# A change to a kernel

A Trainium2 kernel in raw Bass. Each change is traced through the code before it is run; then its result is given, and at the end why.

## The inputs

From the reference program:

~~~python
kernel_name = 'mk_gnn_preln_d4_gnn_r32_f04e7c'
~~~

The reference program's inputs, by name, type and shape:

~~~text
x: float32 [3125, 256]
src: int32 [50000]
dst: int32 [50000]
edge_attr_64: float32 [50000, 64]
edge_type_8: int32 [50000]
edge_weight: float32 [50000]
L0_gnn_weight: float32 [8, 256, 256]
L0_gnn_h_bias: float32 [256]
L0_gnn_loop_weight: float32 [256, 256]
L1_gnn_W1_self: float32 [256, 512]
L1_gnn_W1_neigh: float32 [256, 512]
L1_gnn_b1: float32 [512]
L1_gnn_W2_pool: float32 [512, 512]
L1_gnn_b2_pool: float32 [512]
L1_gnn_W2_self: float32 [512, 512]
L1_gnn_W2_neigh: float32 [512, 512]
L1_gnn_b2: float32 [512]
L1_gnn_W3_neigh: float32 [512, 512]
L1_gnn_b3: float32 [512]
L1_gnn_W4_self: float32 [512, 512]
L1_gnn_W4_neigh: float32 [512, 512]
L1_gnn_b4: float32 [512]
L1_gnn_W_fc: float32 [512, 256]
L1_gnn_b_fc: float32 [256]
L2_gnn_weight: float32 [256, 256]
L3_gnn_weight: float32 [320, 256]
L3_gnn_bias: float32 [256]
~~~

## The kernel

This version passes the check below. Parts that the changes do not touch are left out, as marked.

~~~python
from contextlib import ExitStack
import numpy as np
import concourse.bass as bass
from concourse import mybir
F32 = mybir.dt.float32
BF16 = mybir.dt.bfloat16
I32 = mybir.dt.int32
ALU = mybir.AluOpType
ACT = mybir.ActivationFunctionType
P = 128
UN = 5
def build_gnn(nc, x_in, src_in, dst_in, attr_in, type_in, weight_in,
# ... lines 13 to 15 left out
    N, D = x_in.shape
    (E,) = src_in.shape
    R = w0_in.shape[0]
    HID = w1s_in.shape[1]
    DE = attr_in.shape[1]
    T = 5 * (-(-N // (P * 5)))
    NP = T * P
    TI = T // UN
# ... lines 24 to 28 left out
    SPW = 32
    GB = 8
    ROUNDS = 2 * GB * (-(-(E // P + T) // (2 * GB)))
    RI = ROUNDS // (2 * GB)
# ... lines 33 to 35 left out
    RC = ROUNDS + CAP
    EP = max(p for p in range(1, P + 1) if E % p == 0)
    EC = E // EP
    HC = 40
# ... lines 40 to 44 left out
    KD, KH = D // P, HID // P
    HALVES = [(0, (T + 1) // 2), ((T + 1) // 2, T)]
    HW = HALVES[0][1] * P
    GATHERED = (0, 2, 5)
    PASS = {1: 0, "3b": 1, "3a": 2, 4: 3, 6: 4}
    BLOCKS = 2 * T
    NB = 4
# ... lines 52 to 54 left out
    with ExitStack() as ctx:
        def sb(name, shape, dt=F32):
            return ctx.enter_context(nc.sbuf_tensor(name, shape, dt))
        def sem(name):
            return ctx.enter_context(nc.semaphore(name))
        def sems(prefix, names):
            return {n: sem(f"{prefix}_{n}") for n in names.split()}
# ... lines 62 to 71 left out
        table_y = dram("table_y", [NP + 1, HID])
# ... lines 73 to 81 left out
        H = sb("H", [P, T, HID])
        G = sb("G", [P, GB, HID])
        attr_sum = sb("attr_sum", [P, T, DE])
        idx = sb("idx", [P, 2, RC], I32)
        wt = sb("wt", [P, RC])
        round_tile = sb("round_tile", [1, RC], I32)
        wreg = sb("wreg", [P, 3 * KH * HID])
        tile_in = sb("tile_in", [P, 2, HID])
# ... lines 90 to 95 left out
        row_sum = sb("row_sum", [P, T])
        neg_mean = sb("neg_mean", [P, T])
# ... lines 98 to 103 left out
        win_at = sb("win_at", [P, T], I32)
        attr_at = sb("attr_at", [P, T], I32)
        attr_lo = sb("attr_lo", [P, T])
        attr_hi = sb("attr_hi", [P, T])
        attr_atf = sb("attr_atf", [P, T])
        attr_last = sb("attr_last", [P, T])
        ones_row = sb("ones_row", [1, P])
        rdeg = sb("rdeg", [P, T])
        rdeg1 = sb("rdeg1", [P, T])
# ... lines 113 to 119 stand in the diff
        part_f = sb("part_f", [P, 1])
        ident = sb("ident", [P, P])
        small = sb("small", [P, 8, T])
        ends = sb("ends", [1, T], I32)
        small_i = sb("small_i", [P, 4, T + 1], I32)
        first_recs = sb("first_recs", [P, T, 3], I32)
# ... lines 126 to 149 left out
        ps_o = [ctx.enter_context(nc.psum_tensor(f"ps_o{i}", [P, HID], F32)) for i in range(5)]
        ps_m = ctx.enter_context(nc.psum_tensor("ps_m", [P, HID], F32))
        acc512 = acc[:, :].rearrange("p (t f) -> p t f", t=T)
        acc256 = acc[:, 0:T * D].rearrange("p (t f) -> p t f", t=T)
# ... lines 154 to 160 left out
        w_hp, w_y, w_v = fold
# ... lines 162 to 165 left out
        UPPER = T * D
# ... lines 167 to 186 left out
        def attr_win(t):
            at = KH * HID * (1 + t % 2)
# ... lines 189 to 216 left out
        def rest(n, i):
            at = (9600 if n in ("3a", "3b") else UPPER + UPPER // 2) + (i % 2) * UN * D
# ... lines 219 to 232 left out
        win_in = [sem(f"win_in{i}") for i in range(TI)]
        spb = sems("spb", "run dve window stored")
        ea = sems("ea", "in0 in1 step sum dve load window")
        fo = sems("fo", "turned lhs done out left right bias bcol")
        made = "in turned lhs mm"
        ab = sems("ab", "hot mm copied stored0 stored1")
        ds = sems("ds", "bias part1 rest part2 part3 used mm out rows sent")
        block_in = [sem(f"block_in{b}") for b in range(NB)]
        ranked = [sem(f"ranked{b}") for b in range(NB)]
        L = {"t0": sems("t0", f"{made} out kept sent0 sent1"), "tm": sems("tm", "kept"),
             "thp": sems("thp", f"{made} out"), "tv": sems("tv", f"{made} out"),
             "t2": sems("t2", f"in added moments centred turned lhs mm out"),
             "t3": sems("t3", "kept"), "ro": sems("ro", "turned lhs mm made out")}
# ... lines 246 to 252 stand in the diff
        dve_chain = sem("dve_chain")
        act_chain = sem("act_chain")
        ln_var = sem("ln_var")
        ln_std = sem("ln_std")
        ln_ready = sem("ln_ready")
        whole = sem("whole")
        PER_PASS = GB + ROUNDS
# ... lines 260 to 279 left out
        class Chain:
            def __init__(self, eng, s):
                self.eng, self.sem, self.base, self.n = eng, s, 0, 0
            def __call__(self, ins):
                ins.then_inc(self.sem, 1)
                self.n += 1
            def sync(self):
                self.eng.wait_ge(self.sem, self.base + self.n)
            def link(self, ins):
                self(ins)
                self.sync()
        def w(eng, s, v):
            if not isinstance(v, int) or v > 0:
                eng.wait_ge(s, v)
        def apart(eng):
            eng.nop(nofuse=True)
        def loop(eng, n, body, chain=None, first=0, head=1, tail=0):
            start = chain.n if chain else 0
            for i in range(first, first + head):
                body(i)
            done = chain.n if chain else 0
            per = (done - start) // head if chain else 0
            at = first + head
            if n - tail > at:
                with eng.Fori(at, n - tail) as i:
                    if chain:
                        chain.base, chain.n = (i - at) * per + done, 0
                    body(i)
                    if chain:
                        assert chain.n == per
                if chain:
                    chain.base, chain.n = 0, done + (n - tail - at) * per
            for i in range(n - tail, n):
                body(i)
# ... lines 314 to 319 left out
        def with_next(now, ahead=None, before=None):
            def body(i):
                for u in range(UN):
                    more = not is_last(i, u)
                    j, v = following(i, u)
                    if before and more:
                        before(j, v)
                    if ahead and more and v:
                        ahead(j, v)
                    now(i, u)
                    if ahead and more and not v:
                        ahead(j, v)
            return body
        def slot_sent(eng, ph, i, u):
            if not (isinstance(i, int) and i == 0):
                eng.wait_ge(sent[u], 16 * (SENDERS.index(ph) * TI + i))
# ... lines 336 to 339 left out
        def block_free(eng, k):
            if k % T == T - 1:
                eng.wait_ge(ds["mm"], k // BLOCKS * T + HALVES[k % BLOCKS // T][1])
# ... lines 343 to 352 left out
        def _(sp):
            for a, v in enumerate((dst_in, src_in, type_in)):
                sp.dma_start(edge_i[:, a, :], v.rearrange("(p c) -> p c", p=EP)).then_inc(ld["edges"], 16)
# ... lines 356 to 358 left out
            sp.dma_start(x[:, 0:FT, :], x_in[0:FT * P, :].rearrange("(t p) f -> p t f", p=P)).then_inc(ld["x"], 16)
            sp.wait_ge(ld["zero_x"], 1)
            sp.dma_start(x[0:N - FT * P, FT, :], x_in[FT * P:N, :]).then_inc(ld["x"], 16)
# ... lines 362 to 364 left out
            sp.dma_start(loopw, loop_in.rearrange("(k p) n -> p k n", p=P)).then_inc(ld["w0"], 16)
            sp.dma_start(biasA[:, 0:D], b0_in.rearrange("(a n) -> a n", a=1).to_broadcast([P, D]))\
                .then_inc(ld["w0"], 16)
            sp.wait_ge(pr["const"], 8)
            for table, width in ((table0, R * D), (table_h, D), (table_hp, HID), (table_y, HID),
                                 (table_g, D), (table_2, D), (table_3, D)):
                sp.dma_start(table[NP:NP + 1, :], zeros[0:1, 0:width]).then_inc(ld["zero"], 16)
            sp.dma_start(edge_rec[3 * E:3 * (E + CAP)].rearrange("(a n) -> a n", a=1),
                         zeros[0:1, 0:3 * CAP].bitcast(I32)).then_inc(ld["zero"], 16)
            sp.wait_ge(pr["hot"], 3)
            sp.dma_start(edge_rec[0:3 * E].rearrange("(p c) -> p c", p=EP), edge3.bitcast(I32)).then_inc(ld["zero"], 16)
            sp.wait_ge(pr["key"], 1)
            sp.dma_start(key_dram[:].rearrange("(h l) -> h l", l=P), hist[:, 4, :]).then_inc(ld["keys"], 16)
            sp.wait_ge(ld["keys"], 16)
            sp.dma_start(key_row, key_dram[:].rearrange("(a n) -> a n", a=1).to_broadcast([P, NP]))\
                .then_inc(ld["keys"], 16)
            sp.wait_ge(pr["placed"], 16 * T)
            sp.dma_start(recs[:, :, :], node_rec[:, :].rearrange("(t p) c -> p t c", p=P)).then_inc(ld["nodes"], 16)
            sp.dma_start(first_recs[:, :, :], node_rec[:, :].rearrange("(t p) c -> p t c", p=P)[0:1, :, :].to_broadcast([P, T, 3]))\
# ... lines 384 to 399 stand in the diff
                    sp.wait_ge(block_in[k % NB], 16 * (k // NB + 1))
                    sp.dma_start(adj_ranked[k // T][k % T * P:(k % T + 1) * P, :], adj_in[k % NB][:, 0:(z - a) * P])\
                        .then_inc(ranked[k % NB], 16)
            def adj_blocks(n):
                for b in range(NB):
                    sp.wait_ge(ranked[b], 16 * len(range(b, BLOCKS, NB)))
                sp.wait_ge(acc_done, (3 if n == 6 else 2) * PER_PASS)
                for hb, (a, z) in enumerate(HALVES):
                    for t in range(T):
                        k = PASS[n] * BLOCKS + hb * T + t
                        block_free(sp, k - NB)
                        sp.dma_start(adj_in[k % NB][:, 0:(z - a) * P], adj_ranked[hb][t * P:(t + 1) * P, :])\
                            .then_inc(ranked[k % NB], 16)
# ... lines 413 to 419 stand in the diff
                    rank_blocks()
                if n == 2:
                    sp.wait_ge(L["thp"]["mm"], T)
                    sp.dma_start(wl2[:, :, :], wl2_in.rearrange("(k p) n -> p k n", p=P)).then_inc(ld["l3"], 16)
                    sp.dma_start(wl3[:, 0:KD, :], wl3_in[0:D, :].rearrange("(k p) n -> p k n", p=P)).then_inc(ld["l3"], 16)
                    sp.dma_start(wl3[0:DE, KD, :], wl3_in[D:D + DE, :]).then_inc(ld["l3"], 16)
                    sp.dma_start(biasC[:, 0:D], bl3_in.rearrange("(a n) -> a n", a=1).to_broadcast([P, D]))\
# ... lines 427 to 431 left out
        def _(po):
# ... lines 433 to 435 left out
            po.memset(ident[:, :], 0.0).then_inc(pr["const"], 1)
# ... lines 437 to 440 left out
            po.affine_select(out=ident[:, :], in_=ident[:, :], compare_op=ALU.not_equal, fill=1.0,
# ... lines 442 to 445 left out
            for t in range(T):
                po.indirect_dma_start(out=node_rec[:, :], out_offset=bass.IndirectOffsetOnAxis(ap=pos_i[:, t:t + 1], axis=0),
                                      in_=node_rec_s[:, t, :], in_offset=None).then_inc(pr["placed"], 16)
            po.wait_ge(pr["nodes"], 1)
# ... lines 450 to 456 stand in the diff
            for t in range(T):
                po.wait_ge(L["t0"]["kept"], t + 1)
                po.indirect_dma_start(out=table_x[:, :], out_offset=bass.IndirectOffsetOnAxis(ap=pos_i[:, t:t + 1], axis=0),
                                      in_=x[:, t, :], in_offset=None).then_inc(pr["x"], 16)
            po.wait_ge(pr["flat"], TI)
            q_total = po.value_load(small_i[0:1, 3, 0:1], min_val=0, max_val=SPILLS)
            with po.If(q_total):
                with po.Fori(0, T) as t:
                    n = po.value_load(small_i[0:1, 1, bass.ds(t, 1)], min_val=0, max_val=SPILLS)
                    first = po.value_load(small_i[0:1, 2, bass.ds(t, 1)], min_val=0, max_val=SPILLS)
                    with po.If(n):
                        with po.Fori(0, n) as j:
                            q = nc.s_assert_within(po.snap(first + j), 0, SPILLS - 1, skip_runtime_bounds_check_because="the windows counted by this program are below their bound")
                            po.wait_ge(spb["dve"], 1 + SPB_PER * q + SPB_AT)
                            apart(po)
                            po.indirect_dma_start(out=sp_win[:, :], out_offset=None, in_=rec_row,
                                                  in_offset=bass.IndirectOffsetOnAxis(ap=sp_at[:, :], axis=1))\
                                .then_inc(spb["window"], 16)
                            po.wait_ge(spb["dve"], 1 + SPB_PER * q + SPB_PER)
# ... lines 476 to 486 stand in the diff
                k = hb * T + t
                a, z = HALVES[hb]
                if k >= NB:
                    block_free(po, k - NB)
                    po.wait_ge(ranked[k % NB], 16 * (k // NB))
                po.indirect_dma_start(out=adj_in[k % NB][:, 0:(z - a) * P], out_offset=None, in_=adj[hb][:, :],
                                      in_offset=bass.IndirectOffsetOnAxis(ap=node_of[:, t:t + 1], axis=0))\
                    .then_inc(block_in[k % NB], 16)
            def spilled_rows(n, table, width):
                S = SPL[n]
                with po.If(q_total):
                    if n in PASS:
# ... lines 499 to 501 left out
                        else:
                            po.wait_ge(ds["rows"], k * T)
                        for t in range(T):
                            po.indirect_dma_start(out=table, out_offset=bass.IndirectOffsetOnAxis(ap=node_of[:, t:t + 1], axis=0),
                                                  in_=H[:, t, 0:D], in_offset=None).then_inc(ds["sent"], 16)
                        po.wait_ge(ds["sent"], 16 * T * (k + 1))
                    with po.Fori(0, q_total) as q:
# ... lines 509 to 511 left out
                        with po.Fori(0, SPW) as j:
                            po.wait_ge(S["dve"], (q * SPW + j) * 2 + 2)
                            apart(po)
                            po.indirect_dma_start(out=sp_row[:, 0:width], out_offset=None, in_=table,
                                                  in_offset=bass.IndirectOffsetOnAxis(ap=sp_idx[:, :], axis=0))\
                                .then_inc(S["row"], 16)
                        po.wait_ge(S["dve"], (q + 1) * (2 * SPW) + 1)
                        apart(po)
# ... lines 520 to 539 stand in the diff
                    with po.Fori(0, q_total) as q:
                        po.wait_ge(ea["dve"], q * EA_PER + 1)
                        po.dma_start(sp_rec[:, :], spill[bass.ds(q, 1), :, :].rearrange("q p c -> p (q c)"))\
                            .then_inc(ea["load"], 16)
                        po.wait_ge(ea["dve"], q * EA_PER + 1 + EA_AT)
                        apart(po)
                        po.indirect_dma_start(out=sp_attr, out_offset=None, in_=attr_row,
                                              in_offset=bass.IndirectOffsetOnAxis(ap=sp_at[:, :], axis=1))\
                            .then_inc(ea["window"], 16)
            po.wait_ge(L["t0"]["sent0"], 16 * (UN + (T - UN) // 2))
            po.wait_ge(L["t0"]["sent1"], 16 * ((T - UN) // 2))
            gathers(0, table0[:, :].rearrange("n (r f) -> (n r) f", r=R), D)
            def out_degrees(tiles):
                for t in tiles:
                    po.indirect_dma_start(out=outdeg[:, t:t + 1], out_offset=None, in_=out_dram[:].rearrange("(n a) -> n a", a=1),
                                          in_offset=bass.IndirectOffsetOnAxis(ap=node_of[:, t:t + 1], axis=0))\
                        .then_inc(pr["out_in"], 16)
            def attributes(t):
                if t:
                    po.wait_ge(ea["sum"], max(t - 1, 1))
                po.indirect_dma_start(out=attr_win(t), out_offset=None, in_=attr_row,
                                      in_offset=bass.IndirectOffsetOnAxis(ap=attr_at[:, t:t + 1], axis=1))\
# ... lines 562 to 564 left out
            po.wait_ge(ab["stored0"], 16 * ((T + 1) // 2))
            po.wait_ge(ab["stored1"], 16 * (T // 2))
            po.wait_ge(acc_done, PER_PASS)
            for hb in range(2):
                for t in range(T):
                    adj_block(hb, t)
            spilled_rows(1, table_h[:, :], D)
# ... lines 572 to 578 stand in the diff
            spilled_rows(4, table_g[:, :], D)
            scatter("t2", table_2[:, :], lambda t: H[:, t, 0:D])
            out_degrees(range(2 * T // 3, T))
            gathers(5, table_2[:, :], D)
            spill_attributes()
            po.wait_ge(acc_done, 3 * PER_PASS)
            spilled_rows(6, table_3[:, :], D)
            scatter("ro", out, lambda t: acc256[:, t, :], bounds_check=N - 1, oob_is_err=False)
        @block.scalar
        def _(act):
# ... lines 589 to 592 left out
            def tile_turned(i, u, per=1):
                T_, s = i * UN + u, u % 2
                w(act, S["mm"], (T_ + 1 - lag(u)) * per)
                act.wait_ge(S["turned"], T_ + 1)
                act.activation(tile_T[:, s, :], ps_T[s][:, :], ACT.Copy).then_inc(S["lhs"], 1)
            def folded_in(n, tile):
# ... lines 599 to 605 stand in the diff
                with act.If(act_q_total):
                    act.wait_ge(whole, n + 1)
            roots(0)
            S = L["t0"]
            act.wait_ge(ln_ready, 1)
            def go_in(t, s, ago=2):
                w(act, S["turned"], t + 1 - ago)
                apart(act)
                act.activation(tile_in[:, s, 0:D], x[:, t, :], ACT.Relu, bias=nmr[:, bass.ds(t, 1)],
                               scale=rstd[:, bass.ds(t, 1)]).then_inc(S["in"], 1)
            def turned0(t, s, ago=2):
                w(act, S["mm"], (t + 1 - ago) * 5)
                act.wait_ge(S["turned"], t + 1)
                act.activation(tile_T[:, s, 0:D], ps_T[s][:, 0:D], ACT.Copy).then_inc(S["lhs"], 1)
            def rows_out(t, s, used):
                w(act, S[f"sent{s}"], used * 16)
                for c in range(4):
                    act.wait_ge(S["mm"], t * 5 + c + 1)
                    act.activation(stage[:, s, c * HID:(c + 1) * HID], ps_o[c][:, :], ACT.Copy).then_inc(S["out"], 1)
                act.wait_ge(S["mm"], t * 5 + 5)
                apart(act)
                act.activation(x[:, t, :], ps_o[4][:, 0:D], ACT.Copy).then_inc(S["kept"], 1)
                act.wait_ge(S["out"], t * 4 + 4)
                apart(act)
                act.dma_start(table0[bass.ds(t * P, P), :], stage[:, s, :]).then_inc(S[f"sent{s}"], 16)
# ... lines 631 to 653 left out
            for j, (t, half, window) in enumerate(STEPS):
# ... lines 655 to 665 left out
                if half:
                    hb = 0 if t < HALVES[0][1] else 1
                    at = (t - HALVES[hb][0]) * P
# ... lines 669 to 674 left out
            for a, v in enumerate((b1_in, b2_in, b3_in, b4_in)):
                act.dma_start(f_bcol[:, a, :], v.rearrange("(k p) -> p k", p=P), allow_slow_non_contiguous=True).then_inc(fo["bias"], 16)
            act.dma_start(f_row[0:1, 0, 0:D], bfc_in.rearrange("(a n) -> a n", a=1)).then_inc(fo["bias"], 16)
            act.dma_start(f_row[0:1, 1, :], bp_in.rearrange("(a n) -> a n", a=1)).then_inc(fo["bias"], 16)
            turned, done = 0, 0
            for n, (v, outs) in enumerate(FOLD):
                rows = v.shape[0]
                if n:
                    act.wait_ge(fo["turned"], turned)
                act.dma_start(f_left[:, 0:rows // P, :], v.rearrange("(m p) k -> p m k", p=P)).then_inc(fo["left"], 16)
                for k in range(KH):
# ... lines 686 to 688 left out
                    act.activation(f_leftT[:, k, 0:rows], ps_T[k % 2][:, 0:rows], ACT.Copy).then_inc(fo["lhs"], 1)
                    turned += 1
                for (_, dest, lo, width) in outs:
                    for m in range(rows // P):
                        done += 1
                        act.wait_ge(fo["done"], done)
                        act.activation(dest[:, m, lo:lo + width], ps_o[m][:, 0:width], ACT.Copy).then_inc(fo["out"], 1)
                if n in FOLD_BIAS:
# ... lines 697 to 699 left out
                    act.wait_ge(fo["bias"], 16 * 6)
# ... lines 701 to 706 left out
                    for dest in dests:
                        done += 1
                        act.wait_ge(fo["done"], done)
                        act.activation(dest[:, :], ps_m[:, :], ACT.Copy).then_inc(fo["out"], 1)
# ... lines 711 to 714 left out
            def rows_h(i):
                for u in range(UN):
                    T_ = i * UN + u
                    act.activation(H[:, T_, 0:D], x[:, T_, :], ACT.Relu, bias=nmr[:, T_:T_ + 1],
                                   scale=rstd[:, T_:T_ + 1]).then_inc(S["kept"], 1)
            def split(n, ready):
                d = PASS[n] * TI
                def second(i):
                    act.wait_ge(ds["rest"], d + i + 1)
                    act.activation(part(n, 1, slice(i * UN, (i + 1) * UN)), rest(n, i), ACT.Copy).then_inc(ds["part2"], 1)
                for i in range(TI):
                    ready(i)
                    some = slice(i * UN, (i + 1) * UN)
                    act.activation(part(n, 0, some), rows_of(n, some), ACT.Copy).then_inc(ds["part1"], 1)
# ... lines 729 to 731 left out
            def rows_h_kept(i):
                rows_h(i)
                act.wait_ge(L["tm"]["kept"], (i + 1) * UN)
# ... lines 735 to 742 left out
            def pool_turned(t):
                act.wait_ge(S["turned"], t + 1)
                act.activation(H[:, t, :], ps_T[t % 2][:, :], ACT.Copy).then_inc(S["lhs"], 1)
            def pool_out(t):
                act.wait_ge(S["mm"], t + 1)
                act.activation(acc512[:, POOL_AT[t], :], ps_o[t % 4][:, :], ACT.Relu).then_inc(S["out"], 1)
# ... lines 749 to 754 left out
                if t + 2 < T:
                    pool_in(t + 2)
                pool_out(t)
            S = L["tv"]
# ... lines 759 to 773 stand in the diff
            split("3a", lambda i: None)
            act.wait_ge(ds["mm"], T * (PASS["3a"] + 1))
            split(4, lambda i: act.wait_ge(ds["rows"], (i + 1) * UN))
            S = L["t2"]
            def evacuated2(t):
                act.wait_ge(S["mm"], t + 1)
                act.wait_ge(ln_ready, 3 + t)
                act.activation(H[:, t, 0:D], product_bank(t)[:, 0:D], ACT.Identity, scale=rstd[:, t:t + 1])\
                    .then_inc(S["out"], 1)
            for t in range(T):
# ... lines 784 to 787 left out
                act.activation(tile_T[:, t % 2, 0:D], turning_bank(t)[:, 0:D], ACT.Copy).then_inc(S["lhs"], 1)
# ... lines 789 to 791 left out
                    evacuated2(t)
            act.wait_ge(pr["norm"], 1)
            act.activation(normtmp[:, :, :], normtmp[:, :, :], ACT.Sqrt).then_inc(pr["norm"], 1)
            spilled(5)
# ... lines 796 to 817 stand in the diff
            for t in range(T):
                w(act, S["mm"], t - 1)
                act.wait_ge(S["turned"], t + 1)
                act.activation(tile_T[:, t % 2, 0:D], turning_bank(t)[:, 0:D], ACT.Copy).then_inc(S["lhs"], 1)
                act.activation(tile_T[0:DE, t % 2, D:D + P], turning_bank(t)[0:DE, D:D + P], ACT.Copy).then_inc(S["lhs"], 1)
        @block.tensor
        def _(pe):
            pe.wait_ge(pr["const"], 8)
            def turn(S, T_, s, widths, n_in=1):
                pe.wait_ge(S["in"], (T_ + 1) * n_in)
# ... lines 828 to 840 left out
            def multiply0(t, s):
# ... lines 842 to 851 left out
                pe.matmul(ps_o[4][:, 0:D], ident[:, :], x[:, t, :], start=False, stop=True).then_inc(S["mm"], 1)
# ... lines 853 to 875 left out
            pe.wait_ge(S["kept"], T)
# ... lines 877 to 899 left out
            for n, (v, outs) in enumerate(FOLD):
                rows = v.shape[0]
# ... lines 902 to 947 left out
            def pool():
# ... lines 949 to 958 left out
                pe.wait_ge(ds["bias"], 1)
                for t in range(T):
# ... lines 961 to 966 left out
                    for k in range(KH):
                        mm = pe.matmul(bank[:, :], H[:, t, k * P:(k + 1) * P], w_hp[:, k, :], start=False, stop=k == KH - 1)
                    mm.then_inc(S["mm"], 1)
                pe.wait_ge(S["out"], T)
            def pooled_and_y():
                S = L["tv"]
                def tile(i, u):
                    T_, s = i * UN + u, u % 2
# ... lines 975 to 981 stand in the diff
                    for k in range(KH):
                        mm = pe.matmul(ps_o[u][:, :], tile_T[:, s, k * P:(k + 1) * P], w_v[:, k, :], start=False, stop=k == KH - 1)
                    mm.then_inc(S["mm"], 1)
                for t in range(T):
                    tile(t // UN, t % UN)
                pe.wait_ge(S["out"], T)
            def product(ph, widths, weights, wide, lhs_per=1, n_in=1, row=None, add=None, free="out", ahead=True):
                S = L[ph]
# ... lines 990 to 992 left out
                def multiply(i, u):
                    T_, s = i * UN + u, u % 2
                    pe.wait_ge(S["lhs"], (T_ + 1) * lhs_per)
# ... lines 996 to 1037 left out
            def dense(n, after=None):
                d = PASS[n]
                for hb, (a, z) in enumerate(HALVES):
                    for s in range(T):
                        k = d * BLOCKS + hb * T + s
                        if hb == 0 and s % UN == 0:
                            pe.wait_ge(ds["part3"], d * TI + s // UN + 1)
                        pe.wait_ge((block_in if k < BLOCKS else ranked)[k % NB], 16 * (k // NB + 1))
# ... lines 1046 to 1082 left out
            dense(4, after_dense(L["t2"], PASS[4], turn2, multiply2))
            pe.wait_ge(L["t2"]["out"], T)
            def add_to_x(i, u):
                S = L["t2"]
# ... lines 1087 to 1094 stand in the diff
                w(pe, S["lhs"], 2 * free)
                for k in range(KD):
                    pe.transpose(bank[:, k * P:(k + 1) * P], acc256[:, t, k * P:(k + 1) * P], ident[:, :])
                return pe.transpose(bank[0:DE, D:D + P], attr_sum[:, t, :], ident[:, :])
            def multiply6(t, bank, free):
                S = L["ro"]
                pe.wait_ge(S["lhs"], 2 * (t + 1))
                w(pe, S["made"], free)
                for k, wide in enumerate([P] * KD + [DE]):
# ... lines 1104 to 1108 left out
        def _(ve):
# ... lines 1110 to 1113 left out
            ch(ve.tensor_copy(iota_f[:, :], iota_i[:, :]))
            ch(ve.tensor_copy(part_f[:, :], part_i[:, :]))
            ch(ve.tensor_copy(iota_b, iota_i[:, :]))
            ch(ve.memset(idx[:, 0, :], ZROW))
            ch(ve.memset(idx[:, 1, :], ZROW * R))
# ... lines 1119 to 1125 stand in the diff
            ch(ve.tensor_scalar(attr_last[:, :], cap_of[:, :], -1.0, float(E), ALU.mult, ALU.add))
            ch.link(ve.tensor_scalar(part_q[:, 0:1], part_i[:, :], 5, None, ALU.logical_shift_right))
            ch(ve.tensor_copy(part_qf[:, :], part_q[:, 0:1]))
            ve.wait_ge(ld["edges"], 64)
            for a in range(2):
# ... lines 1131 to 1137 left out
            ve.scalar_tensor_tensor(out=e3i[:, :, 1], in0=edge_i[:, 1, :], scalar=float(R), in1=edge_i[:, 2, :],
                                    op0=ALU.mult, op1=ALU.add).then_inc(pr["hot"], 1)
            ve.tensor_copy(e3[:, :, 2], edge_i[:, 3, :].bitcast(F32)).then_inc(pr["hot"], 1)
            def layer_norm(n):
# ... lines 1142 to 1152 left out
                ve.scalar_tensor_tensor(out=nmr[:, :], in0=mv[:, :, 0], scalar=-1.0, in1=rstd[:, :],
                                        op0=ALU.mult, op1=ALU.mult).then_inc(ln_ready, 1)
# ... lines 1155 to 1157 left out
            ve.tensor_scalar(loopw, loopw, HALF, None, ALU.mult).then_inc(ld["loopw"], 1)
            def hot(a, step, s):
                at = bass.ds(step * HC, HC)
# ... lines 1161 to 1190 left out
            for t in range(T):
                ch.link(ve.tensor_scalar(cmp_out, key_row, cols[:, 2, t:t + 1], None, ALU.is_gt, ALU.add,
                                         accum_out=pos_f[:, t:t + 1]))
# ... lines 1194 to 1202 left out
            ve.tensor_scalar(win_at[:, :], recs[:, :, 2], 3.0, None, ALU.mult).then_inc(pr["nodes"], 1)
            ch(ve.memset(small[:, 0, :], 1.0))
            ch(ve.tensor_copy(small[:, 6, :], first_recs[:, :, 1]))
            ch.link(ve.tensor_copy(top_deg[:, :], top_recs[:, :, 1]))
# ... lines 1207 to 1213 stand in the diff
            ch.link(ve.tensor_tensor(caps[:, :], caps[:, :], cap_of[:, :], ALU.min))
            ch(ve.tensor_tensor(degc[:, :], degf[:, :], caps[:, :], ALU.min))
            ch.link(ve.tensor_tensor(small[:, 7, :], small[:, 6, :], caps[:, :], ALU.subtract))
            ch.link(ve.tensor_scalar(small_i[:, 3, 0:T], small[:, 7, :], 0.0, float(SPW - 1), ALU.max, ALU.add))
            ch.link(ve.tensor_scalar(small_i[:, 1, 0:T], small_i[:, 3, 0:T], 5, None, ALU.logical_shift_right))
            ch.link(ve.tensor_copy(small[:, 4, :], small_i[:, 1, 0:T]))
            ch.link(ve.tensor_tensor_scan(small[:, 5, :], small[:, 0, :], small[:, 4, :], 0.0, ALU.mult, ALU.add))
# ... lines 1221 to 1228 stand in the diff
                some = bass.ds(i * UN, UN)
                rec = win[:, some, :].rearrange("p t (j c) -> p t j c", c=3)
                ch.link(ve.tensor_tensor(flat_in, iota_f[:, 0:CAP].unsqueeze(1).to_broadcast([P, UN, CAP]),
                                         bc(degc[:, some], CAP), ALU.is_lt))
                ch(ve.scalar_tensor_tensor(out=flat_row, in0=rec[:, :, :, 0], scalar=-float(ZROW),
                                           in1=flat_in, op0=ALU.add, op1=ALU.mult))
                ch(ve.scalar_tensor_tensor(out=flat_row0, in0=rec[:, :, :, 1], scalar=-float(ZROW * R),
                                           in1=flat_in, op0=ALU.add, op1=ALU.mult))
                ch.sync()
                ch(ve.tensor_scalar(slots_w[:, some, :], flat_row[:, :, 0:SLOTS], float(ZROW), None, ALU.add))
# ... lines 1239 to 1245 stand in the diff
                    weight = win[:, t, :].bitcast(F32).rearrange("p (j c) -> p j c", c=3)[:, :, 2]
                    ch(ve.tensor_tensor(wt[:, at], weight, flat_in[:, u, :], ALU.mult))
                    ch(ve.tensor_scalar(idx[:, 0, at], flat_row[:, u, :], float(ZROW), None, ALU.add))
                    ch(ve.tensor_scalar(idx[:, 1, at], flat_row0[:, u, :], float(ZROW * R), None, ALU.add))
                    ch(ve.tensor_copy(round_tile[0:1, at], sp_tile[0:1, bass.ds(t, 1)].to_broadcast([1, CAP])))
# ... lines 1251 to 1257 stand in the diff
            with ve.If(q_total):
                with ve.Fori(0, T) as t:
                    run = Chain(ve, spb["run"])
                    run.base = t * 2
                    run(ve.tensor_scalar(sp_run[:, 0:1], startf[:, bass.ds(t, 1)], caps[:, bass.ds(t, 1)], None, ALU.add))
                    run.link(ve.tensor_scalar(sp_run[:, 1:2], degf[:, bass.ds(t, 1)], caps[:, bass.ds(t, 1)], None, ALU.subtract))
                    apart(ve)
                    n = ve.value_load(small_i[0:1, 1, bass.ds(t, 1)], min_val=0, max_val=SPILLS)
# ... lines 1266 to 1300 left out
            def tile_turned(S, wide, last=None):
                def step(i, u):
                    T_, s = i * UN + u, u % 2
                    w(ve, S["mm"], T_ + 1 - lag(u))
                    ve.wait_ge(S["turned"], T_ + 1)
                    ve.tensor_copy(tile_T[:, s, 0:wide], ps_T[s][:, 0:wide]).then_inc(S["lhs"], 1)
                    if last:
                        ve.tensor_copy(tile_T[0:last, s, wide:wide + P], ps_T[s][0:last, wide:wide + P]).then_inc(S["lhs"], 1)
# ... lines 1309 to 1314 left out
            def spilled_rows(n, wide, kind, view):
                S = SPL[n]
                ve.memset(next(marks), 0.0).then_inc(S["dve"], 1)
                with ve.If(q_total):
                    with ve.Fori(0, q_total) as q:
# ... lines 1320 to 1322 left out
                        at = SPW if n == 0 else 0
                        with ve.Fori(0, SPW) as j:
                            m = q * SPW + j
                            ve.wait_ge(S["dve"], m * 2 + 1)
                            ve.tensor_copy(sp_idx[:, :], sp_rec[:, bass.ds(j + at, 1)]).then_inc(S["dve"], 1)
# ... lines 1328 to 1332 left out
            def rounds(n, wide, kind, beside=None, turns=0, between=None):
# ... lines 1334 to 1338 left out
                def body(i):
                    for h in range(2):
                        first = i * 2 * GB + h * GB
                        _, tiles = nc.values_load_multi_w_load_instructions(
                            round_tile[0:1, bass.ds(first, GB)], engines=[ve.engine], min_val=0, max_val=T - 1,
                            skip_runtime_bounds_check_because="the numbers of tiles, written by this program")
                        for u in range(GB):
                            ve.wait_ge(gather_in[h][u], (g * RI + i + 1) * 16)
                            ve.wait_ge(acc_done, first_round(n) + first + u)
                            fold_in(view, tiles[u], gathered(wide, h, u), wt[:, bass.ds(first + u, 1)], kind).then_inc(acc_done, 1)
# ... lines 1349 to 1356 left out
            def split(n):
                d = PASS[n] * TI
                def third(i):
                    ve.wait_ge(ds["part2"], d + i + 1)
                    ve.tensor_tensor(part(n, 2, slice(i * UN, (i + 1) * UN)), rest(n, i),
                                     part(n, 1, slice(i * UN, (i + 1) * UN)), ALU.subtract).then_inc(ds["part3"], 1)
                for i in range(TI):
# ... lines 1364 to 1367 left out
                    ve.tensor_tensor(rest(n, i), rows_of(n, some), part(n, 0, some), ALU.subtract).then_inc(ds["rest"], 1)
# ... lines 1369 to 1371 left out
            def collect(n, each=None, late=False):
                d = PASS[n] * T
                for t in range(T):
# ... lines 1375 to 1378 left out
                    elif n == 4:
                        ve.scalar_tensor_tensor(out=x[:, t, :], in0=dense_out(t), scalar=rdeg[:, t:t + 1], in1=x[:, t, :],
                                                op0=ALU.mult, op1=ALU.add).then_inc(ds["out"], 1)
                    elif n == 6:
                        ve.tensor_tensor(acc256[:, t, :], dense_out(t), acc256[:, t, :], ALU.add).then_inc(ds["out"], 1)
                    else:
                        ve.tensor_copy(acc256[:, t, :], dense_out(t)).then_inc(ds["out"], 1)
# ... lines 1386 to 1398 left out
            def slot_numbers():
                ve.wait_ge(ld["slots"], 64)
                ve.wait_ge(L["t0"]["mm"], 5 * T)
# ... lines 1402 to 1475 left out
            for a, row in enumerate((biasB, biasC)):
                rows = slice(0, 65)
# ... lines 1478 to 1486 left out
            ve.memset(next(marks), 0.0).then_inc(ds["bias"], 1)
            collect(1)
            spilled_rows(1, D, "sum", acc256)
            for u in range(UN):
                ve.wait_ge(sent[u], 16 * TI * (SENDERS.index("thp") + 1))
            rounds(2, HID, "max")
            ve.wait_ge(L["tv"]["in"], T)
            ch.link(ve.tensor_tensor(x[:, :, :], x[:, :, :], biasA[:, 0:D].unsqueeze(1).to_broadcast([P, T, D]), ALU.add))
            split("3b")
            for u in range(UN):
                ve.wait_ge(sent[u], 16 * TI * (SENDERS.index("tv") + 1))
# ... lines 1498 to 1503 left out
            for i in range(TI):
# ... lines 1505 to 1507 left out
                for t in range(i * UN, (i + 1) * UN):
                    ve.scalar_tensor_tensor(out=H[:, t, 0:D], in0=H[:, t, D:2 * D], scalar=rdeg1[:, t:t + 1],
                                            in1=biasA[:, D:2 * D], op0=ALU.mult, op1=ALU.add).then_inc(ds["rows"], 1)
# ... lines 1511 to 1534 left out
            def rows3():
                ve.wait_ge(L["t3"]["kept"], T)
                ve.tensor_scalar(std[:, :], squares[:, :], 1.0 / D, EPS, ALU.mult, ALU.add).then_inc(ln_var, 1)
# ... lines 1538 to 1540 left out
                for t in range(T):
                    ve.tensor_scalar(H[:, t, 0:D], acc256[:, t, :], rstd[:, t:t + 1], None, ALU.mult).then_inc(ds["rows"], 1)
                ve.wait_ge(ds["rows"], 2 * T)
# ... lines 1544 to 1583 left out
~~~

## The check

Each version is built for the chip and then run in the instruction-level simulator with its race detector on. The run must end, and the outputs must be finite and agree with the reference within bounds. A version can fail by a data race, a semaphore race, a deadlock, NaN or inf, wrong values, a read of memory that it has not written, or a refusal by the build. The simulator fills memory that was never written with NaN and refuses most reads of bytes that still belong to an earlier tile. The race detector takes semaphore waits and drains, with what follows from them, as order. Queue order serves between TensorE's matmuls and transposes, except in the row-tile case below; on another engine it does not order a compute instruction's write after an earlier compute instruction's read, whatever the distance. It also counts as data races, when nothing orders them, two engines on one PSUM bank and 32-partition quadrant, reads included; two matmuls from different row tiles of one tiling mode into one bank and quadrant; and two Pool instructions in which different Q7 cores both read or both write the same 16 partitions, the cores being counted from each operand's start partition. A wait on an engine's compute instruction covers its earlier compute instructions. Most reads of SBUF or PSUM bytes last written under another tensor's name are refused, padding included.

## Change 1, to the kernel above

~~~diff
--- before.py
+++ after.py
@@ -113,7 +113,6 @@
         norm_in = sb("norm_in", [P, T])
         norm_out = sb("norm_out", [P, T])
         normtmp = sb("normtmp", [P, 2, T])
-        slot_idx = sb("slot_idx", [P, 2, GB], I32)
         iota_i = sb("iota_i", [P, P], I32)
         iota_f = sb("iota_f", [P, P])
         part_i = sb("part_i", [P, 1], I32)
@@ -246,7 +245,6 @@
         SENDERS = "thp tv t2 ro".split()
         sent = [sem(f"sent{u}") for u in range(UN)]
         gather_in = [[sem(f"gather_in{h}_{u}") for u in range(GB)] for h in range(2)]
-        rows_in = [sem(f"rows_in{h}") for h in range(2)]
         acc_done = sem("acc_done")
         sp_row_in = sem("sp_row_in")
         SPL = [{**sems(f"spl{n}", "dve load"), "row": sp_row_in} for n in range(7)]
@@ -384,16 +382,6 @@
                 .then_inc(ld["nodes"], 16)
             sp.dma_start(top_recs[:, :, :], node_rec[0:TOPS, :].rearrange("(a t) c -> a t c", a=1).to_broadcast([P, TOPS, 3]))\
                 .then_inc(ld["nodes"], 16)
-            def row_numbers(n):
-                kind = 1 if n == 0 else 0
-                g = GATHERED.index(n)
-                def body(i):
-                    for h in range(2):
-                        for u in range(GB):
-                            w(sp, gather_in[h][u], (g * RI + i) * 16)
-                        sp.dma_start(slot_idx[:, h, :], idx[:, kind, bass.ds(i * 2 * GB + h * GB, GB)])\
-                            .then_inc(rows_in[h], 16)
-                loop(sp, RI, body)
             def rank_blocks():
                 for k in range(BLOCKS):
                     a, z = HALVES[k // T]
@@ -413,7 +401,6 @@
             sp.wait_ge(pr["flat"], TI)
             sp.dma_start(slots_dram[:, :], slots).then_inc(ld["slots_out"], 16)
             for n in GATHERED:
-                row_numbers(n)
                 if n == 0:
                     sp.wait_ge(pr["out_counts"], 1)
                     sp.dma_start(out_dram[:].rearrange("(h l) -> h l", l=P), src_counts).then_inc(pr["out_stored"], 16)
@@ -450,7 +437,7 @@
             po.wait_ge(ld["zero"], 16 * 9)
             rec_row = edge_rec[:].rearrange("(a n) -> a n", a=1)
             attr_row = attr_in.rearrange("(a n) c -> a (n c)", a=1)
-            for t in range(T):
+            for t in reversed(range(T)):
                 po.indirect_dma_start(out=win[:, t, :], out_offset=None, in_=rec_row,
                                       in_offset=bass.IndirectOffsetOnAxis(ap=win_at[:, t:t + 1], axis=1))\
                     .then_inc(win_in[t // UN], 16)
@@ -476,11 +463,11 @@
                             po.dma_start(spill[bass.ds(q, 1), :, :].rearrange("q p c -> p (q c)"), sp_rec[:, :])\
                                 .then_inc(spb["stored"], 16)
                             po.wait_ge(spb["stored"], q * 16 + 16)
-            def scatter(ph, table, rows, **bound):
-                for t in range(T):
-                    po.wait_ge(L[ph]["out"], t + 1)
+            def scatter(ph, table, rows, order=range(T), **bound):
+                for k, t in enumerate(order):
+                    po.wait_ge(L[ph]["out"], k + 1)
                     po.indirect_dma_start(out=table, out_offset=bass.IndirectOffsetOnAxis(ap=node_of[:, t:t + 1], axis=0),
-                                          in_=rows(t), in_offset=None, **bound).then_inc(sent[t % UN], 16)
+                                          in_=rows(t), in_offset=None, **bound).then_inc(sent[k % UN], 16)
                 for u in range(UN):
                     po.wait_ge(sent[u], 16 * TI * (SENDERS.index(ph) + 1))
             def adj_block(hb, t):
@@ -520,20 +507,19 @@
                         po.inc_swdge_sem([S["row"]], [16 * SPW], mode="sub")
             def gathers(n, table, width):
                 g = GATHERED.index(n)
-                def body(i):
+                kind = 1 if n == 0 else 0
+                for i in range(RI):
                     for h in range(2):
-                        po.wait_ge(rows_in[h], (g * RI + i + 1) * 16)
                         for u in range(GB):
-                            if width == HID or isinstance(i, int) and i == 0:
+                            if width == HID or i == 0:
                                 po.wait_ge(acc_done, g * PER_PASS + i * 2 * GB + h * GB + u + 1 if width == HID
                                            else g * PER_PASS + (GB if h else u + 1))
                             else:
                                 po.wait_ge(acc_done, g * PER_PASS + (i - 1) * 2 * GB + h * GB + u + 1 + GB)
-                            apart(po)
+                            r = (2 * i + h) * GB + u
                             po.indirect_dma_start(out=gathered(width, h, u), out_offset=None, in_=table,
-                                                  in_offset=bass.IndirectOffsetOnAxis(ap=slot_idx[:, h, u:u + 1], axis=0))\
+                                                  in_offset=bass.IndirectOffsetOnAxis(ap=idx[:, kind, r:r + 1], axis=0))\
                                 .then_inc(gather_in[h][u], 16)
-                loop(po, RI, body)
                 spilled_rows(n, table, width)
             def spill_attributes():
                 with po.If(q_total):
@@ -572,7 +558,7 @@
             scatter("thp", table_hp[:, :], lambda t: acc512[:, POOL_AT[t], :])
             gathers(2, table_hp[:, :], HID)
             po.wait_ge(acc_done, 2 * PER_PASS)
-            scatter("tv", table_y[:, :], lambda t: H[:, t, :])
+            scatter("tv", table_y[:, :], lambda t: H[:, t, :], reversed(range(T)))
             for t in range(T):
                 attributes(t)
             spilled_rows(3, table_y[:, :], HID)
@@ -599,7 +585,7 @@
                 if n in PASS:
                     act.wait_ge(ds["out"], PASS[n] * T + tile + 1)
                     return
-                last = act.value_load(ends[0:1, bass.ds(tile, 1)], min_val=1, max_val=ROUNDS)
+                last = act.value_load(ends[0:1, tile:tile + 1], min_val=1, max_val=ROUNDS)
                 act.wait_ge(acc_done, first_round(n) + last)
                 apart(act)
             def spilled(n):
@@ -759,15 +745,16 @@
             spilled(2)
             def max_tile(i, u):
                 T_, s = i * UN + u, u % 2
-                folded_in(2, T_)
+                t = T - 1 - T_
+                folded_in(2, t)
                 w(act, S["turned"], T_ + 1 - lag(u))
-                apart(act)
-                act.activation(tile_in[:, s, :], acc512[:, T_, :], ACT.Copy).then_inc(S["in"], 1)
+                act.activation(tile_in[:, s, :], acc512[:, t, :], ACT.Copy).then_inc(S["in"], 1)
                 tile_turned(i, u)
                 act.wait_ge(S["mm"], T_ + 1)
-                apart(act)
-                act.activation(H[:, T_, :], ps_o[u][:, :], ACT.Copy).then_inc(S["out"], 1)
-            loop(act, TI, with_next(max_tile))
+                act.activation(H[:, t, :], ps_o[u][:, :], ACT.Copy).then_inc(S["out"], 1)
+            body = with_next(max_tile)
+            for i in range(TI):
+                body(i)
             act.wait_ge(L["tv"]["out"], T)
             split("3b", lambda i: None)
             act.wait_ge(ds["mm"], T * (PASS["3b"] + 1))
@@ -796,22 +783,25 @@
             def tile3(i, u):
                 S = L["t2"]
                 T_, s = i * UN + u, u % 2
-                at = bass.ds(T_, 1)
-                folded_in(5, T_)
-                act.activation(tile_in[:, s, 0:D], acc256[:, T_, :], ACT.Relu).then_inc(S["in"], 1)
+                t = T - 1 - T_
+                at = slice(t, t + 1)
+                folded_in(5, t)
+                act.activation(tile_in[:, s, 0:D], acc256[:, t, :], ACT.Relu).then_inc(S["in"], 1)
                 act.wait_ge(S["added"], T_ + 1)
                 apart(act)
-                act.activation(x[:, T_, :], ps_o[u][:, 0:D], ACT.Copy, accum_out=row_sum[:, at]).then_inc(S["moments"], 1)
+                act.activation(x[:, t, :], ps_o[u][:, 0:D], ACT.Copy, accum_out=row_sum[:, at]).then_inc(S["moments"], 1)
                 act.wait_ge(S["moments"], T_ * 3 + 1)
                 apart(act)
                 act.activation(neg_mean[:, at], row_sum[:, at], ACT.Identity, scale=-1.0 / D).then_inc(S["moments"], 1)
                 act.wait_ge(S["moments"], T_ * 3 + 2)
                 apart(act)
-                act.activation(tile_in[:, s, D:2 * D], x[:, T_, :], ACT.Square, bias=neg_mean[:, at],
+                act.activation(tile_in[:, s, D:2 * D], x[:, t, :], ACT.Square, bias=neg_mean[:, at],
                                accum_out=squares[:, at]).then_inc(S["moments"], 1)
                 S = L["t3"]
-                act.activation(acc256[:, T_, :], x[:, T_, :], ACT.Relu, bias=neg_mean[:, bass.ds(T_, 1)]).then_inc(S["kept"], 1)
-            loop(act, TI, with_next(tile3))
+                act.activation(acc256[:, t, :], x[:, t, :], ACT.Relu, bias=neg_mean[:, at]).then_inc(S["kept"], 1)
+            body = with_next(tile3)
+            for i in range(TI):
+                body(i)
             roots(2 + T)
             split(6, lambda i: act.wait_ge(ds["rows"], T + (i + 1) * UN))
             S = L["ro"]
@@ -975,7 +965,7 @@
                     w(pe, S["out"], T_ + 1 - UN)
                     pe.matmul(ps_o[u][:, :], ones_b[:, :], bias_parts[:, 1, :], start=True, stop=False)
                     for k in range(KH):
-                        pe.matmul(ps_o[u][:, :], H[:, T_, k * P:(k + 1) * P], w_y[:, k, :], start=False, stop=False)
+                        pe.matmul(ps_o[u][:, :], H[:, T - 1 - T_, k * P:(k + 1) * P], w_y[:, k, :], start=False, stop=False)
                     w(pe, S["lhs"], T_ + 1 - lag(u))
                     turn(S, T_, s, [P] * KH)
                     pe.wait_ge(S["lhs"], T_ + 1)
@@ -1087,8 +1077,10 @@
                 T_, s = i * UN + u, u % 2
                 pe.wait_ge(S["in"], T_ + 1)
                 pe.matmul(ps_o[u][:, 0:D], ident[:, :], tile_in[:, s, 0:D], start=True, stop=False)
-                pe.matmul(ps_o[u][:, 0:D], ident[:, :], x[:, T_, :], start=False, stop=True).then_inc(S["added"], 1)
-            loop(pe, TI, with_next(add_to_x))
+                pe.matmul(ps_o[u][:, 0:D], ident[:, :], x[:, T - 1 - T_, :], start=False, stop=True).then_inc(S["added"], 1)
+            body = with_next(add_to_x)
+            for i in range(TI):
+                body(i)
             def turn6(t, bank, free):
                 S = L["ro"]
                 pe.wait_ge(ds["out"], PASS[6] * T + t + 1)
@@ -1119,7 +1111,7 @@
             ch(ve.memset(wt[:, :], 0.0))
             ch(ve.memset(bias_parts[:, :, :], 0.0))
             ch(ve.memset(ones_b[:, :], 1.0))
-            ch(ve.memset(round_tile[:, :], T - 1))
+            ch(ve.memset(round_tile[:, :], 0))
             ch(ve.memset(attr_sum[:, :, :], 0.0))
             ch.link(ve.memset(cap_of[:, :], float(SLOTS)))
             ch.link(ve.memset(cap_of[:, 0:1], float(CAP)))
@@ -1207,7 +1199,7 @@
             ch.link(ve.tensor_reduce(small[:, 6, 0:1], top_deg[:, :], mybir.AxisListType.X, ALU.max))
             ch.link(ve.tensor_tensor(small[:, 1, :], small[:, 6, :], cap_of[:, :], ALU.min))
             ch.link(ve.tensor_tensor_scan(small[:, 2, :], small[:, 0, :], small[:, 1, :], 0.0, ALU.mult, ALU.add))
-            ch.link(ve.tensor_tensor(small[:, 3, :], small[:, 2, :], small[:, 1, :], ALU.subtract))
+            ch.link(ve.tensor_scalar(small[:, 3, :], small[:, 2, :], -1.0, small[:, 2, T - 1:T], ALU.mult, ALU.add))
             ch(ve.tensor_scalar(small_i[:, 0, 0:T], small[:, 3, :], float(ROUNDS), None, ALU.min))
             ch.link(ve.tensor_scalar(caps[:, :], small[:, 3, :], -1.0, float(ROUNDS), ALU.mult, ALU.add))
             ch.link(ve.tensor_scalar(caps[:, :], caps[:, :], 0.0, None, ALU.max))
@@ -1221,8 +1213,9 @@
             ch(ve.tensor_tensor(small_i[:, 2, 0:T], small[:, 5, :], small[:, 4, :], ALU.subtract))
             ch.link(ve.tensor_copy(small_i[:, 3, 0:1], small[:, 5, T - 1:T]))
             ch(ve.tensor_copy(sp_tile[:, :], iota_f[:, 0:T]))
-            ch.link(ve.tensor_scalar(ends[:, :], small[0:1, 2, :], float(ROUNDS), None, ALU.min))
-            ch.link(ve.memset(ends[:, T - 1:T], ROUNDS))
+            ch.link(ve.tensor_tensor(small[0:1, 7, :], small[0:1, 3, :], small[0:1, 1, :], ALU.add))
+            ch.link(ve.tensor_scalar(ends[:, :], small[0:1, 7, :], float(ROUNDS), 1.0, ALU.min, ALU.max))
+            ch.link(ve.memset(ends[:, 0:1], ROUNDS))
             ch.link(ve.memset(slots_w[:, T, :], ZROW))
             def flatten(i):
                 ve.wait_ge(win_in[i], 16 * UN)
@@ -1239,7 +1232,7 @@
                 if i == 0:
                     ch(ve.tensor_scalar(slots_w[:, T, 0:CAP - SLOTS], flat_row[:, 0, SLOTS:CAP], float(ZROW), None, ALU.add))
                 apart(ve)
-                for u in range(UN):
+                for u in reversed(range(UN)):
                     t = i * UN + u
                     off = ve.value_load(small_i[0:1, 0, bass.ds(t, 1)], min_val=0, max_val=ROUNDS)
                     at = bass.ds(off, CAP)
@@ -1251,7 +1244,7 @@
                     ch.sync()
                     apart(ve)
                 ve.memset(mask[:, 1, :], 0.0).then_inc(pr["flat"], 1)
-            for i in range(TI):
+            for i in reversed(range(TI)):
                 flatten(i)
             ve.memset(next(marks), 0.0).then_inc(spb["dve"], 1)
             q_total = ve.value_load(small_i[0:1, 3, 0:1], min_val=0, max_val=SPILLS)
~~~

### Trace

1. The hunks, in order.
- `slot_idx` (SBUF) and the `rows_in` semaphores go.
- SP loses `row_numbers` and its calls, with its `gather_in` waits.
- Pool window loads into `win` run `reversed(range(T))`.
- `scatter` takes an `order`, and counts `out` and `sent` by position `k`.
- `gathers` is unrolled; its offsets come straight from `idx`.
- The `tv` scatter is reversed.
- ACT: `ends` is sliced by a Python index; `max_tile` and `tile3` use t = T-1-T_ and are unrolled.
- PE: `H` in tv and `x` in `add_to_x` use T-1-T_.
- DVE: `round_tile` filled with 0; `small[:, 3, :]` is total minus running sum; `ends` recomputed; `flatten` runs from high tiles to low.

2. New round offsets. `small[:, 2, :]` is the inclusive sum of tile counts. For counts 9, 6, 4 it is 9, 15, 19, and `2 * -1.0 + small[:, 2, T - 1:T]` gives 10, 4, 0. Tile T-1 starts at 0, tile 0 last. The pointer scalar is fp32 [P,1], legal beside an immediate, and the producing scan is a `ch.link`, so the write has landed. Input and output rows differ. The starts are right.

3. Does the reverse flattening leave correct rows? Each tile writes CAP columns at its offset. Tile 2 writes 0..CAP-1, then tile 1 writes from 4, then tile 0 from 10. Each next start is previous start plus count, with count at most `cap_of` and so at most CAP, leaving no gap. Columns past a node's degree hold ZROW and weight 0. Both loops, `reversed(range(TI))` and `reversed(range(UN))`, follow this order, and `ch.sync()` stands between tiles. A forward order would have destroyed data; this one does not. Offsets are clipped to ROUNDS, and ROUNDS+CAP is exactly the width RC.

4. Padding rounds. After tile 0's window, `round_tile` keeps the memset value 0, `idx` keeps ZROW, `wt` 0. These fold zero rows into tile 0. In the max pass the table rows are ReLU outputs (`pool_out` uses `ACT.Relu`), so a zero changes nothing; ordinary padding inside a tile does the same. Tile 0 must therefore be complete only at ROUNDS, and `memset(ends[:, 0:1], ROUNDS)` says so.

5. `ends` elsewhere: start + count gives 19, 10, 4, then min ROUNDS, max 1. The load has `min_val=1`; an empty last tile would give 0, which the max lifts to 1. Every value lies in 1..ROUNDS. `small[0:1, 7, :]` is reused: its earlier reader, the `small_i[:, 3, 0:T]` computation, was linked, so no write races a read. With end 1 the wait is `first_round(n) + 1`, after the GB initial marks, so the accumulator of an empty tile is initialised.

6. Overflow. Could more tiles spill than before? With nodes sorted by degree, the first degree of tile t is at most every degree of tile t-1, so tiles 1..T-1 together need at most E/P rounds. ROUNDS is at least about E/P + T, so only tile 0 can be clipped by the budget, and it keeps about T rounds. `caps` is formed from `small[:, 3, :]` and feeds both `degc` and the spill count, so clipped edges go to the spill windows. SPILLS itself is left out; the number of clipped tiles does not grow.

7. Windows. Pool loads tile t on `win_in[t // UN]`; DVE waits `16 * UN` on `win_in[i]`. With T = 10, the first five loads raise `win_in[1]` to 80 and `flatten(1)` runs first. For `i == 0`, `slots_w[:, T, ...]` is written from `flat_row[:, 0, ...]`, after the linked memset to ZROW. `pr["flat"]` still reaches TI, and all waits printed ask for TI.

8. Gathers. Is `idx` complete before Pool reads it? Pool has `po.wait_ge(pr["flat"], TI)` earlier in its stream; the DVE memset that raises it follows `ch.sync()`. r = (2i+h)*GB+u: i=0,h=0,u=0 gives 0; i=1,h=1,u=3 gives 27; the last gives 16*RI-1 = ROUNDS-1. These match the DVE's `first + u`. The offset AP is [P,1] int32, the shape used with `win_at`. No printed line rewrites `idx` afterwards, so removing double buffering leaves no overwrite of offsets in flight.

9. Reuse of the gather slots. For HID at i=1,h=0,u=0 the wait is g*PER_PASS+17, that is 8 initial marks plus 9 folds, hence fold 8, the last user of slot 0. For D width at i=1,h=0,u=0 it is g*PER_PASS+9, fold 0, the last user of that half. Fold 0 itself waited on `gather_in[0][0]`, so the next increment on that semaphore comes after the wait. The same holds at the last trip. No semaphore mix.

10. Waits lost on SP. Its `gather_in` waits held later DMAs back. The `src_counts` store waits on `pr["out_counts"]`; `rank_blocks` waits on `block_in`; `adj_blocks` waits on `acc_done` at 2 or 3 PER_PASS and on `block_free`. The loads of `wl2`, `wl3`, `biasC` may now go earlier, gated by `L["thp"]["mm"]` at T. Is `biasC` still being read for the bias parts? `pool()` waits `ds["bias"]` 1 before its multiplies, and DVE signals that after the reading loop, so mm at T covers it. The placement of `wl2` and `wl3` is left out; if they reuse the `w_hp` third, the last reader is those thp matmuls. This remains the unclosed place.

11. tv. At T_=0, t=T-1: PE reads `H[:, T - 1, ...]`, ACT copies `acc512[:, T-1]`, waits mm 1, and writes `H[:, T-1, :]`. Those H reads precede the mm increment. At T_=T-1 it is tile 0, ends = ROUNDS. `pool()` has already waited for every `lhs`, so all H tiles were written. Pool scatter k waits out k+1 and sends T-1-k with `node_of` of that tile: consistent. `sent[k % UN]` gains 16*TI on each u, as the closing waits ask. The iterator is used once.

12. t2/t3. PE adds `tile_in` (acc256 of t) to `x[:, T-1-T_]`; ACT writes the same x tile after `added` T_+1. `ps_o[u]` is rewritten at T_+5 only after `in` T_+6, which ACT issues after its read of T_; a wait on ACT's instruction covers earlier ones. `tile_in` slot s is rewritten only after `added` T_+1. `moments` counts stay T_*3+1, +2. Statistics use `at` for t, and later consumers wait for all T.

13. Unrolling. With ints, `w` skips non-positive values, and `bass.ds` and `apart` are dropped only where addresses are static. `is_last` and `following` are left out, but without `ahead` or `before` their results are unused. ACT makes 2T value loads; DVE's `flatten` already unrolls T of them. A hidden caller passing a register to `folded_in` would break the new slice; none is printed.

14. Weighing. No fault was found in the printed lines. The riskiest new accesses are the direct `idx` reads, closed by `po.wait_ge(pr["flat"], TI)`, and the earlier weight loads on SP, held by `L["thp"]["mm"]` with their aliasing unseen. A data race there is the leading alternative. The forecast is a pass.

Verdict before the run: it passes the check (chance of passing: 77 in 100).

### Result

The version failed with a data race.

~~~text
RaceCondition: Single-core race (core 0)
WRITE(G) without proper synchronization with prior op READ(G) that updates ranked0 to 208, but this WRITE only waited on ranked0 >= 192. Both are SDMA packets (numbered per (queue, engine) ring, over the whole run, in the order their producers registered them): prior is packets on HWDGE queue of SP (qSPDynamicHW) engines 0,1,2,3,4,5,6,7,8,9,10,11,12,13,14,15 (#80 on engine 0); current is packets on SWDGE queue 0 (qPoolDynamic) engines 0,1,2,3,4,5,6,7,8,9,10,11,12,13,14,15 (#582 on engine 0): different DMA queues, and nothing but a waited semaphore orders packets across queues. Remedy: wait the [cut]
Prior Instruction I-189 :  SP DMACopy wait:S[block_in0]>=208 out=[dt.bfloat16@adj_ranked1_set+4521984:[[1536, 128], [1, 1536]]] in=[dt.bfloat16@G_set:[[8192, 128], [1, 1536]]] queue=qSPDynamicHW mode=Copy oob_is_err=True cce_op=AluOpType.bypass single_packet=False ant_dge_precooked=True  update:S[ranked0]+=16
Current Instruction I-3215 :  PL DMACopy out=[dt.float32@G_set:[[4096, 128], [1, 512]]] in=[dt.float32@table_hp_set:[[512, 3201], [1, 512]], dt.int32@idx_set:[[914, 128], [1, 1]], R[Pool_last_index_3213]] queue=qPoolDynamic mode=Copy oob_is_err=True cce_op=AluOpType.bypass single_packet=False ant_dge_precooked=False  update:S[gather_in0_0]+=16
~~~

## Trying a fix

The prior is SP's rank store I-189: it reads a block of `G` after `block_in0` >= 208 and raises `ranked0` to 208. The current is Pool's `table_hp` gather I-3215, which writes `G`. `table_hp` has 3201 rows, so T = 25 and BLOCKS = 50; block 48 is the thirteenth on buffer 0. `adj_block` waits only `16 * (k // NB)`, 192 at k = 48, which covers block 44's store. Before the change, `row_numbers(2)` put its `slot_idx` DMA behind the stores in SP's rings, and Pool's `rows_in` wait covered their reads. Dropping that wait set the race off. The last stores on buffers 1, 2 and 3 are uncovered alike. Pool must wait for all four full counts before `gathers(2, ...)`, the first printed `G` gather after them. The message's remedy is cut.

~~~diff
--- before.py
+++ after.py
@@ -557,4 +557,6 @@
             spilled_rows(1, table_h[:, :], D)
             scatter("thp", table_hp[:, :], lambda t: acc512[:, POOL_AT[t], :])
+            for b in range(NB):
+                po.wait_ge(ranked[b], 16 * len(range(b, BLOCKS, NB)))
             gathers(2, table_hp[:, :], HID)
             po.wait_ge(acc_done, 2 * PER_PASS)
~~~

The waits ask for 208, 208, 192 and 192, the totals of `rank_blocks`, so every store has read its block before the gathers write `G`. Those stores need only `block_in`, already issued by Pool, so no cycle appears. Later `ranked` increments come from `adj_blocks`, behind `acc_done` at 2 * PER_PASS, hence after these waits. The remaining risk is another order that `rows_in` or SP's `gather_in` waits supplied, chiefly around the later weight loads. Chance of passing: 82 in 100.

The patched version passed the check.

The run confirms that the four waits remove the reported race and that it hid no second fault the check could find; the patched version was not run on a chip. The patch is a cure: Pool now starts the `table_hp` gathers only once every rank store has landed. It gives up overlap of the last stores with the first of those gathers, and nothing of the change. The waits could also stand straight after the `adj_block` loop, before `spilled_rows(1, ...)`. The try says that Pool must wait for all four counts, which is stricter than the rule: block 49's store is the last in the same SP rings, so `ranked[1]` at 208 also covers the earlier stores' reads; that smaller patch was not run. That buffers 1, 2 and 3 lie in `G` too is inferred, since the lines that place `adj_in` are left out and the message shows only buffer 0.

## Why change 1 failed

By the Trainium skill's DMA page, within one queue of one engine a later completion means that earlier descriptors have finished reading; across queues only a completion semaphore gives order. The `rows_in` cover held because the stores and the `slot_idx` DMA both span 128 partitions and so use all 16 engines. On a chip the overwrite is equally unordered and could corrupt `adj_ranked`. The dense pass and pooling in between make it unlikely in practice; not run.

The trace in hindsight. Step 10 went wrong. It asked which SP DMAs could now start early, and closed `rank_blocks` with "waits on `block_in`", which orders only the start of its reads. It never asked who waits for `ranked` to reach its last value. Step 9 checked reuse of the gather slots against folds alone, and step 8 looked only at `idx`.

The printed code gave the test. `adj_blocks` on SP loads only `adj_in`, yet waits for `acc_done` at whole passes, which points to memory shared with the gather slots. From there, the last value in Pool's `po.wait_ge(ranked[k % NB], 16 * (k // NB))` had to be held against the number of stores on each semaphore.

Step 14's leading alternative named the right kind of failure in the wrong place: the patched version adds nothing for `wl2` or `wl3`, and the message does not name them.

To carry over. When a helper DMA and its semaphore are deleted, list every earlier DMA on that queue whose reads the consumer's wait also covered. For each, find what still puts the end of its reads before the overwrite of its source bytes: for example a wait that reaches its own full count, or one on a later DMA behind it in every ring it uses.
